# A change to a kernel

A Trainium2 kernel in Tile for eight cores. Each change is traced through the code before it is run; then its result is given, and at the end why.

## The inputs

From the reference program:

~~~python
kernel_name = 'mk_hybrid_d1_jaxref_r8_ac2b22'
~~~

The reference program's inputs, by name, type and shape, before any split over the cores:

~~~text
L0_attn_a_x: bfloat16 [4, 512, 128]
L0_attn_a_norm_weight: bfloat16 [128]
L0_attn_a_w_qkv: bfloat16 [384, 128]
L0_attn_a_temperature: bfloat16 [8, 1, 1]
L0_attn_a_w_out: bfloat16 [128, 128]
L0_attn_b_W_qkv: bfloat16 [128, 384]
L0_attn_b_b_qkv: bfloat16 [384]
L0_attn_b_W_proj: bfloat16 [128, 128]
L0_attn_b_b_proj: bfloat16 [128]
L0_ffn_router_w: bfloat16 [8, 128]
L0_ffn_actor_w1: bfloat16 [50, 128]
L0_ffn_actor_b1: bfloat16 [50]
L0_ffn_actor_w2: bfloat16 [6, 50]
L0_ffn_actor_b2: bfloat16 [6]
L0_ffn_gate_w: bfloat16 [8, 336, 128]
L0_ffn_up_w: bfloat16 [8, 336, 128]
L0_ffn_down_w: bfloat16 [8, 128, 336]
~~~

## The kernel

This version passes the check below.

~~~python
import math
from concourse import bass, mybir
from concourse.masks import make_identity
from concourse.replica_groups import *
from concourse.libnrt import *
dt = mybir.dt
A = mybir.AluOpType
F = mybir.ActivationFunctionType
AX = mybir.AxisListType
BF, H16, F32 = dt.bfloat16, dt.float16, dt.float32
GRP = [list(range(8))]
NEG = -1e30
SC = 8 ** -0.5
T1, T2, T3, T4 = -math.log(9.0), -math.log(3.0), math.log(0.85 / 0.15), math.log(19.0)
GS = 2.0 ** -9
def input_shard_spec():
    c8 = ("core_a", "core_b", "hbm")
    return {
        "L0_attn_a_x": (("core_a", "core_b"), None, None),
        "L0_ffn_gate_w": (c8, None, None),
        "L0_ffn_up_w": (c8, None, None),
        "L0_ffn_down_w": (c8, None, None),
    }
def popc(m):
    return bin(m).count("1")
WARM = {}
class Filled:
    def __init__(self, eng):
        self.eng, self.n, self.src = eng, 0, None
    def ahead(self):
        for _ in range(WARM.get(self.n, 0) if self.src else 0):
            ps, a = self.src
            self.eng.matmul(ps[:], lhsT=a[:], rhs=a[:], start=True, stop=True)
        self.n += 1
    def matmul(self, *a, **k):
        self.ahead()
        return self.eng.matmul(*a, **k)
    def transpose(self, *a, **k):
        self.ahead()
        return self.eng.transpose(*a, **k)
class Turn:
    def __init__(self, pool, n):
        self.pool, self.n, self.k = pool, n, 0
    def tile(self, shape, d, name):
        self.k += 1
        return self.pool.tile(shape, d, name=f"{name}{self.k % self.n}")
def kernel(tc, ins, outs):
    nc = tc.nc
    V, S, P, T = nc.vector, nc.scalar, nc.gpsimd, Filled(nc.tensor)
    xin = ins["L0_attn_a_x"]
    out = outs[0]
    ET = mybir.EngineType
    with tc.sbuf_pool(name="c", bufs=1) as c, tc.sbuf_pool(name="w", bufs=2) as w, \
            tc.psum_pool(name="pt", bufs=1) as pt, tc.psum_pool(name="pg", bufs=1) as pg, \
            tc.psum_pool(name="pu", bufs=1) as pu, \
            tc.psum_pool(name="pw", bufs=1) as pw, \
            tc.manual_schedule(engines={ET.PE, ET.Activation, ET.DVE, ET.Pool}):
        pt, pg, pu = Turn(pt, 3), Turn(pg, 2), Turn(pu, 2)
        def sb(shape, d, name):
            return c.tile(shape, d, name=name)
        x4 = sb([128, 4, 128], BF, "x4")
        gw = sb([112, 3, 128], BF, "gw")
        uw = sb([112, 3, 128], BF, "uw")
        dw = sb([128, 336], BF, "dw")
        wqkv = sb([128, 3, 128], BF, "wqkv")
        nwb = sb([128, 1], BF, "nwb")
        tpb = sb([128, 1], BF, "tpb")
        wo = sb([128, 128], BF, "wo")
        w1 = sb([50, 128], BF, "w1")
        rw = sb([8, 128], BF, "rw")
        w2 = sb([6, 50], BF, "w2")
        b1b = sb([128, 1], BF, "b1b")
        b2b = sb([1, 6], BF, "b2b")
        wb = sb([128, 3, 128], BF, "wb")
        wp = sb([128, 128], BF, "wp")
        bq3 = sb([128, 3], BF, "bq3")
        bp = sb([1, 128], BF, "bp")
        b1x = ins["L0_ffn_actor_b1"].rearrange("(p o) -> p o", o=1)
        tp = ins["L0_attn_a_temperature"].rearrange("h a b -> h (a b)")
        L = nc.sync.dma_start
        L(out=x4[:], in_=xin[0].rearrange("(p t) c -> p t c", t=4))
        nc.scalar.dma_start(out=gw[:], in_=ins["L0_ffn_gate_w"][0].rearrange("(p t) h -> p t h", t=3))
        L(out=uw[:], in_=ins["L0_ffn_up_w"][0].rearrange("(p t) h -> p t h", t=3))
        nc.scalar.dma_start(out=wqkv[:], in_=ins["L0_attn_a_w_qkv"].rearrange("(k p) c -> p k c", k=3))
        L(out=dw[:], in_=ins["L0_ffn_down_w"][0])
        L(out=nwb[:], in_=ins["L0_attn_a_norm_weight"].rearrange("(p o) -> p o", o=1))
        L(out=tpb[:], in_=tp.unsqueeze(1).to_broadcast([8, 16, 1]))
        L(out=wo[:], in_=ins["L0_attn_a_w_out"][:, :])
        L(out=w1[:], in_=ins["L0_ffn_actor_w1"][:, :])
        L(out=rw[:], in_=ins["L0_ffn_router_w"][:, :])
        P.memset(b1b[:], 8.0)
        L(out=b1b[0:50], in_=b1x)
        L(out=b1b[64:114], in_=b1x)
        L(out=w2[:], in_=ins["L0_ffn_actor_w2"][:, :])
        L(out=b2b[:], in_=ins["L0_ffn_actor_b2"].rearrange("(o p) -> o p", o=1))
        L(out=wb[:], in_=ins["L0_attn_b_W_qkv"].rearrange("d (k e) -> d k e", k=3))
        L(out=wp[:], in_=ins["L0_attn_b_W_proj"][:, :])
        L(out=bq3[:], in_=ins["L0_attn_b_b_qkv"].rearrange("(k p) -> p k", p=128))
        L(out=bp[:], in_=ins["L0_attn_b_b_proj"].rearrange("(o p) -> o p", o=1))
        hv = nc.vector.partition_id() % 2
        S.preload_act_table_set("natural_log_exp_and_others")
        idb = sb([128, 128], BF, "idb")
        make_identity(nc, idb[:])
        idh = sb([128, 128], H16, "idh")
        onesb = sb([128, 128], BF, "onesb")
        V.memset(onesb[:], 1.0)
        wps = pw.tile([128, 128], F32, name="wps")
        T.src = (wps, onesb)
        eps11 = sb([128, 1], F32, "eps11")
        V.memset(eps11[:], 1e-11)
        nT4 = sb([128, 1], F32, "nT4")
        V.memset(nT4[:], -T4)
        eps5 = sb([128, 1], F32, "eps5")
        V.memset(eps5[:], 1e-5)
        onesh = sb([128, 128], H16, "onesh")
        V.memset(onesh[:], 1.0)
        zrow = sb([1, 256], BF, "zrow")
        V.memset(zrow[:], 0.0)
        mhalf = sb([128, 2], F32, "mhalf")
        V.memset(mhalf[:], -0.5)
        w1p = sb([64, 128], BF, "w1p")
        V.memset(w1p[:], 0.0)
        w2n = sb([8, 64], F32, "w2n")
        V.memset(w2n[:], 0.0)
        b2c = sb([1, 8], F32, "b2c")
        V.memset(b2c[:], -1e4)
        pick = sb([1, 64], F32, "pick")
        V.memset(pick[:], 0.0)
        V.memset(pick[:, 50:51], 1.0 / 16)
        w2f = sb([128, 16], F32, "w2f")
        V.memset(w2f[:], 0.0)
        make_identity(nc, idh[:])
        blk = sb([8, 8, 16], BF, "blk")
        P.memset(blk[:], -NEG)
        P.affine_select(out=blk[:], in_=blk[:], compare_op=A.is_equal, fill=0.0, base=0,
                        pattern=[[-1, 8], [0, 16]], channel_multiplier=1)
        neg = sb([1, 128], BF, "neg")
        P.memset(neg[:], NEG)
        blk1 = sb([8, 128], BF, "blk1")
        P.memset(blk1[:], 1.0)
        P.affine_select(out=blk1[:], in_=blk1[:].rearrange("p (a b) -> p a b", a=8), compare_op=A.is_equal, fill=0.0, base=0,
                        pattern=[[-1, 8], [0, 16]], channel_multiplier=1)
        idf = sb([128, 128], F32, "idf")
        P.tensor_copy(out=idf[:], in_=idb[:])
        tri = sb([128, 2, 8, 8], F32, "tri")
        P.memset(tri[:], 0.0)
        for e in range(1, 8):
            P.memset(tri[:, :, e, 0:e], 1.0)
        after = sb([128, 2, 8, 8], F32, "after")
        for e in range(8):
            P.memset(after[:, :, e, :], (7.0 - e) / 8)
        myg = sb([128, 336], BF, "myg")
        myu = sb([128, 336], BF, "myu")
        myd = sb([112, 3, 128], BF, "myd")
        psg = pt.tile([128, 336], BF, name="tp")
        for t in range(3):
            T.transpose(psg[:, t * 112:(t + 1) * 112], gw[:, t, :], idb[:112, :112])
        psu = pt.tile([128, 336], BF, name="tp")
        for t in range(3):
            T.transpose(psu[:, t * 112:(t + 1) * 112], uw[:, t, :], idb[:112, :112])
        psd = pg.tile([112, 3, 128], BF, name="g")
        dw3 = dw[:].rearrange("h (p t) -> h t p", t=3)
        for t in range(3):
            T.transpose(psd[:, t, :], dw3[:, t, :], idb[:])
        psw = pu.tile([128, 3, 128], BF, name="u")
        for k in range(3):
            T.transpose(psw[:, k, :], wqkv[:, k, :], idb[:])
        mv = sb([128, 4, 2], F32, "mv")
        z = sb([128, 4, 128], H16, "z")
        rs = sb([128, 4], F32, "rs")
        st4 = sb([128, 4, 6], F32, "st4")
        for t in range(4):
            V.bn_stats(out=st4[:, t, :], in_=x4[:, t, :])
        for t in range(4):
            V.bn_aggr(out=mv[:, t, :], in_=st4[:, t, :])
        V.tensor_copy(out=myg[:], in_=psg[:])
        lnv = sb([128, 4], F32, "lnv")
        S.activation(out=lnv[:], in_=mv[:, :, 1], func=F.Ln, scale=1.0 + 1e-6, bias=eps11[:])
        S.activation(out=rs[:], in_=lnv[:], func=F.Exp, scale=-0.5)
        S.copy(out=myu[:], in_=psu[:])
        S.copy(out=myd[:], in_=psd[:])
        for t in range(4):
            V.tensor_scalar(out=z[:, t, :], in0=x4[:, t, :], scalar1=mv[:, t, 0:1], scalar2=rs[:, t:t + 1],
                            op0=A.subtract, op1=A.mult)
        nw = sb([128, 1], F32, "nw")
        P.tensor_copy(out=nw[:], in_=nwb[:])
        etmp = sb([128, 1], F32, "etmp")
        P.tensor_scalar(out=etmp[:], in0=tpb[:], scalar1=math.log(1.0 / GS), scalar2=None, op0=A.add)
        allg = sb([128, 8, 336], BF, "allg")
        allu = sb([128, 8, 336], BF, "allu")
        alld = sb([112, 8, 384], BF, "alld")
        with tc.collective(replica_groups=GRP, shared_outs=[allg[:], allu[:], alld[:]], sems=3) as cc:
            i1 = cc.remote_dma_broadcast_einops(allg[:], myg[:], remote_sem=cc.sems[0], repeat="R p f -> S p R f")
            P.tensor_copy(out=w1p[0:50, :], in_=w1[:])
            b1f = sb([128, 1], F32, "b1f")
            P.tensor_copy(out=b1f[:], in_=b1b[:])
            P.tensor_scalar(out=w2n[0:6, 0:50], in0=w2[:], scalar1=0.5, scalar2=None, op0=A.mult)
            P.tensor_copy(out=b2c[:, 0:6], in_=b2b[:])
            allx = [sb([128, 8, 128], BF, f"allx_{j}") for j in range(2)]
            for j in range(2):
                P.memset(allx[j][:], 0.0)
            idm = sb([128, 4, 128], BF, "idm")
            for i, cf in enumerate((2.0, 7.0, 5.0, 2.5)):
                P.tensor_scalar(out=idm[:, i, :], in0=idb[:], scalar1=cf, scalar2=None, op0=A.mult)
            bqb = sb([128, 2, 128], BF, "bqb")
            P.tensor_copy(out=bqb[:, 0, :], in_=bq3[:, 0:1].to_broadcast([128, 128]))
            P.tensor_copy(out=bqb[:, 1, :], in_=bq3[:, 2:3].to_broadcast([128, 128]))
            i2 = cc.remote_dma_broadcast_einops(allu[:], myu[:], remote_sem=cc.sems[1], repeat="R p f -> S p R f")
            i3 = cc.remote_dma_broadcast_einops(alld[:], myd[:].rearrange("p t h -> p (t h)"), remote_sem=cc.sems[2], repeat="R p f -> S p R f")
            cc.wait_inc(cc.sems[0], i1, acquire=[allg[:]])
            cc.wait_inc(cc.sems[1], i2, acquire=[allu[:]])
            cc.wait_inc(cc.sems[2], i3, acquire=[alld[:]])
        wT = sb([128, 3, 128], H16, "wT")
        wqkT = wT[:, 0:2, :].rearrange("p k o -> p (k o)")
        S.activation(out=wT[:], in_=psw[:], func=F.Copy, scale=nw[:])
        G = pg.tile([128, 128], F32, name="g")
        for t in range(4):
            T.matmul(G[:], lhsT=z[:, t, :], rhs=z[:, t, :], start=(t == 0), stop=(t == 3))
        zo = sb([128, 2, 128], H16, "zo")
        V.tensor_copy(out=zo[:].unsqueeze(2), in_=z[:].rearrange("p (j h) c -> p j h c", h=2)[:, :, bass.ds(hv, 1), :])
        Gs = sb([128, 128], H16, "Gs")
        V.tensor_scalar(out=Gs[:], in0=G[:], scalar1=GS, scalar2=None, op0=A.mult)
        xo = sb([128, 2, 128], BF, "xo")
        V.tensor_copy(out=xo[:].unsqueeze(2), in_=x4[:].rearrange("p (j h) c -> p j h c", h=2)[:, :, bass.ds(hv, 1), :])
        pso = pt.tile([128, 128], BF, name="tp")
        T.transpose(pso[:], wo[:], idb[:])
        pszo = pt.tile([128, 256], H16, name="tp")
        for j in range(2):
            T.transpose(pszo[:, j * 128:(j + 1) * 128], zo[:, j, :], idh[:])
        GW = pu.tile([128, 256], F32, name="u")
        T.matmul(GW[:], lhsT=Gs[:], rhs=wqkT, start=True, stop=True)
        zoT = sb([128, 256], H16, "zoT")
        S.copy(out=zoT[:], in_=pszo[:])
        prod = sb([128, 256], H16, "prod")
        V.tensor_tensor(out=prod[:], in0=GW[:], in1=wqkT, op=A.mult)
        gwk = sb([128, 128], H16, "gwk")
        S.copy(out=gwk[:], in_=GW[:, 128:256])
        NR = pg.tile([128, 130], F32, name="g")
        T.matmul(NR[:, 0:128], lhsT=onesh[:], rhs=prod[:, 128:256], start=True, stop=True)
        T.matmul(NR[:, 128:129], lhsT=prod[:, 0:128], rhs=onesh[:, 0:1], start=True, stop=True)
        SS = pu.tile([128, 128], F32, name="u")
        T.matmul(SS[:], lhsT=neg[:], rhs=onesb[0:1, :], start=True, stop=False)
        T.matmul(SS[:], lhsT=blk1[:], rhs=blk[:].rearrange("p a b -> p (a b)"), start=False, stop=False)
        T.matmul(SS[:], lhsT=wT[:, 0, :], rhs=gwk[:], start=False, stop=True)
        nrm = sb([128, 130], F32, "nrm")
        V.tensor_scalar(out=nrm[:, 0:129], in0=NR[:, 0:129], scalar1=1e-24 * GS, scalar2=None, op0=A.max)
        psv = pt.tile([128, 256], F32, name="tp")
        T.matmul(psv[:], lhsT=wT[:, 2, :], rhs=zoT[:], start=True, stop=True)
        S.activation(out=nrm[:, 0:129], in_=nrm[:, 0:129], func=F.Ln, scale=1.0 / GS)
        rk = sb([128, 128], F32, "rk")
        rq = sb([128, 1], F32, "rq")
        S.activation(out=rk[:], in_=nrm[:, 0:128], func=F.Exp, scale=-0.5)
        S.activation(out=rq[:], in_=nrm[:, 128:129], func=F.Exp, scale=-0.5, bias=etmp[:])
        woT = sb([128, 128], H16, "woT")
        S.copy(out=woT[:], in_=pso[:])
        lg = sb([128, 128], F32, "lg")
        mx = sb([128, 1], F32, "mx")
        V.tensor_tensor_reduce(out=lg[:], in0=SS[:], in1=rk[:], scale=1.0, scalar=-3e38, op0=A.mult, op1=A.max, accum_out=mx[:])
        nmx = sb([128, 1], F32, "nmx")
        V.tensor_scalar(out=nmx[:], in0=mx[:], scalar1=rq[:], scalar2=-1.0, op0=A.mult, op1=A.mult)
        at = sb([128, 128], F32, "at")
        sm = sb([128, 1], F32, "sm")
        vT = sb([128, 256], H16, "vT")
        S.copy(out=vT[:], in_=psv[:])
        S.activation(out=at[:], in_=lg[:], func=F.Exp, bias=nmx[:], scale=rq[:], accum_out=sm[:])
        psr = pt.tile([128, 72], BF, name="tp")
        T.transpose(psr[:, 0:64], w1p[:], idb[:64, :64])
        T.transpose(psr[:, 64:72], rw[:], idb[:8, :8])
        rwT = sb([128, 72], BF, "rwT")
        V.tensor_copy(out=rwT[:], in_=psr[:])
        V.reciprocal(out=sm[:], in_=sm[:])
        ath = sb([128, 128], H16, "ath")
        V.tensor_scalar(out=ath[:], in0=at[:], scalar1=sm[:], scalar2=None, op0=A.mult)
        ps2 = pt.tile([128, 8], F32, name="tp")
        for o in (0, 64):
            T.matmul(ps2[o:o + 64, :], lhsT=w2n[:], rhs=idf[0:8, 0:8], start=True, stop=False)
            T.matmul(ps2[o:o + 64, :], lhsT=pick[:], rhs=b2c[:], start=False, stop=True)
        V.tensor_copy(out=w2f[0:64, 0:8], in_=ps2[0:64, :])
        V.tensor_copy(out=w2f[64:128, 8:16], in_=ps2[64:128, :])
        Bp = pg.tile([128, 128], F32, name="g")
        T.matmul(Bp[:], lhsT=ath[:], rhs=woT[:], start=True, stop=True)
        Bh = sb([128, 128], H16, "Bh")
        V.tensor_copy(out=Bh[:], in_=Bp[:])
        x1 = [sb([128, 128], F32, f"x1_{j}") for j in range(2)]
        Y = [pu.tile([128, 128], F32, name="u") for _ in range(2)]
        for j in range(2):
            T.matmul(Y[j][:], lhsT=vT[:, j * 128:(j + 1) * 128], rhs=Bh[:], start=True, stop=True)
        def ln_rstd(x, n, j, act=False):
            m = sb([128, 2], F32, f"mv{n}{j}")
            st = sb([128, 6], F32, f"bst{n}{j}")
            v = sb([128, 1], F32, f"ve{n}{j}")
            r = sb([128, 1], F32, f"r{n}{j}")
            V.bn_stats(out=st[:], in_=x[:])
            V.bn_aggr(out=m[:], in_=st[:])
            if act:
                S.activation(out=v[:], in_=m[:, 1:2], func=F.Ln, bias=eps5[:])
                S.activation(out=r[:], in_=v[:], func=F.Exp, scale=-0.5)
            else:
                V.tensor_scalar(out=v[:], in0=m[:, 1:2], scalar1=1e-5, scalar2=None, op0=A.add)
                P.tensor_tensor(out=r[:], in0=v[:], in1=mhalf[:, 0:1], op=A.pow)
            return m, r
        def norm(out, x, mr):
            V.tensor_scalar(out=out[:], in0=x[:], scalar1=mr[0][:, 0:1], scalar2=mr[1][:], op0=A.subtract, op1=A.mult)
        BL = [(e, t) for e in range(8) for t in range(3)]
        class FFN:
            def __init__(f, n):
                f.n = n
                f.zf, f.zT, f.zL, f.psz = [None] * 2, [None] * 2, [None] * 2, [None] * 2
                f.g, f.u, f.uc, f.s = [[[None] * 6, [None] * 6] for _ in range(4)]
                f.h = [[None] * 6, [None] * 6]
                f.y = [[None] * 4, [None] * 4]
                f.pr = [[None] * 3, [None] * 3]
                f.O = [None] * 2
            def znorm(f, x, mr, j):
                f.zf_norm(x, mr, j)
                f.zt(j)
            def zf_norm(f, x, mr, j):
                f.zf[j] = sb([128, 128], F32, f"zf{f.n}{j}")
                norm(f.zf[j], x, mr)
            def zt(f, j):
                f.psz[j] = pt.tile([128, 128], F32, name="tp") if f.n == 1 else pg.tile([128, 128], F32, name="g")
                T.transpose(f.psz[j][:], f.zf[j][:], idf[:])
            def zevac(f, j):
                f.zT[j] = sb([128, 128], H16, f"zT{f.n}{j}")
                V.tensor_copy(out=f.zT[j][:], in_=f.psz[j][:])
            def zlow(f, j):
                f.zL[j] = sb([128, 128], H16, f"zL{f.n}{j}")
                V.tensor_tensor(out=f.zL[j][:], in0=f.psz[j][:], in1=f.zT[j][:], op=A.subtract)
            def gate(f, j, q):
                f.g[j][q] = pg.tile([128, 4, 128], F32, name="g")
                for i, (e, t) in enumerate(BL[4 * q:4 * q + 4]):
                    T.matmul(f.g[j][q][0:112, i, :], lhsT=allg[:, e, t * 112:(t + 1) * 112], rhs=f.zT[j][:], start=True, stop=True)
            def silu(f, j, q):
                f.s[j][q] = w.tile([112, 4, 128], H16, name=f"s{j}{q}")
                S.activation(out=f.s[j][q][:], in_=f.g[j][q][0:112], func=F.Silu)
            def up(f, j, q):
                f.u[j][q] = pu.tile([128, 4, 128], F32, name="u")
                for i, (e, t) in enumerate(BL[4 * q:4 * q + 4]):
                    T.matmul(f.u[j][q][0:112, i, :], lhsT=allu[:, e, t * 112:(t + 1) * 112], rhs=f.zT[j][:], start=True, stop=True)
            def uevac(f, j, q):
                f.uc[j][q] = w.tile([112, 4, 128], H16, name=f"uc{j}{q}")
                S.copy(out=f.uc[j][q][:], in_=f.u[j][q][0:112])
            def mul(f, j, q, eng, u):
                f.h[j][q] = w.tile([112, 4, 128], H16, name=f"h{j}{q}")
                eng.tensor_tensor(out=f.h[j][q][:], in0=f.s[j][q][:], in1=u, op=A.mult)
            def router(f):
                f.R = pg.tile([128, 144], F32, name="g")
                for j in range(2):
                    for src, a, b in ((f.zT[j], True, False), (f.zL[j], False, True)):
                        T.matmul(f.R[j * 64:(j + 1) * 64, 16:144], lhsT=rwT[:, 0:64], rhs=src[:], start=a, stop=b)
                for j in range(2):
                    for src, a, b in ((f.zT[j], True, False), (f.zL[j], False, True)):
                        T.matmul(f.R[:, j * 8:(j + 1) * 8], lhsT=src[:], rhs=rwT[:, 64:72], start=a, stop=b)
            def klm(f):
                f.KL = pg.tile([128, 2, 8], F32, name="g")
                T.matmul(f.KL[:].rearrange("p j k -> p (j k)"), lhsT=f.ge[:], rhs=w2f[:], start=True, stop=True)
            def router_steps(f):
                t = lambda n, sh, d=F32: w.tile(sh, d, name=n)
                f.a1, f.a2, f.th, f.ge = [t(n, [128, 128]) for n in ("a1", "a2", "th", "ge")]
                f.lgt, f.dd, f.den, f.ex, f.kx, f.km, f.rank = [t(n, [128, 2, 8]) for n in ("lgt", "dd", "den", "ex", "kx", "km", "rank")]
                f.lm, f.es, f.kf = [t(n, [128, 2]) for n in ("lm", "es", "kf")]
                f.ki = t("ki", [128, 2, 8], dt.uint32)
                f.cmp, f.cmq = t("cmp", [128, 2, 8, 8]), t("cmq", [128, 2, 8, 8])
                f.sc = sb([128, 2, 8], F32, f"sc{f.n}")
                bc = lambda x: x[:].unsqueeze(2).to_broadcast([128, 2, 8])
                other = f.lgt[:].unsqueeze(2).to_broadcast([128, 2, 8, 8])
                mine = f.lgt[:].unsqueeze(3).to_broadcast([128, 2, 8, 8])
                two = lambda g: [g(j) for j in range(2)]
                return {
                    "Rm": f.router,
                    "r1": lambda: V.tensor_scalar(out=f.a1[:], in0=f.R[:, 16:144], scalar1=b1f[:], scalar2=None, op0=A.add),
                    "r2": lambda: V.tensor_copy(out=f.lgt[:], in_=f.R[:, 0:16].rearrange("p (a b) -> p a b", a=2)),
                    "r3": lambda: V.tensor_tensor(out=f.a2[:], in0=f.a1[:], in1=f.a1[:], op=A.mult),
                    "r4": lambda: V.tensor_tensor(out=f.cmp[:], in0=other, in1=mine, op=A.is_ge),
                    "q1": lambda: P.tensor_tensor(out=f.cmp[:], in0=f.cmp[:], in1=tri[:], op=A.mult),
                    "q2": lambda: P.tensor_tensor(out=f.cmq[:], in0=f.cmp[:], in1=f.cmp[:].rearrange("p a e g -> p a g e"), op=A.subtract),
                    "q3": lambda: P.tensor_tensor(out=f.cmq[:], in0=f.cmq[:], in1=after[:], op=A.add),
                    "r5": lambda: V.reduce_max(out=f.lm[:], in_=f.lgt[:], axis=AX.X),
                    "r6": lambda: V.scalar_tensor_tensor(out=f.a2[:], in0=f.a2[:], scalar=1.0 / 0.044715, in1=f.a1[:], op0=A.add, op1=A.mult),
                    "r7": lambda: V.tensor_tensor(out=f.dd[:], in0=f.lgt[:], in1=bc(f.lm), op=A.subtract),
                    "t1": lambda: S.activation(out=f.th[:], in_=f.a2[:], func=F.Tanh, scale=0.044715 * math.sqrt(2.0 / math.pi)),
                    "t2": lambda: S.activation(out=f.dd[:], in_=f.dd[:], func=F.Tanh, scale=0.5),
                    "r8": lambda: V.scalar_tensor_tensor(out=f.ge[:], in0=f.th[:], scalar=1.0, in1=f.a1[:], op0=A.add, op1=A.mult),
                    "r9": lambda: V.tensor_scalar(out=f.den[:], in0=f.dd[:], scalar1=-1.0, scalar2=1.0, op0=A.mult, op1=A.add),
                    "r10": lambda: V.reciprocal(out=f.den[:], in_=f.den[:]),
                    "r11": lambda: V.scalar_tensor_tensor(out=f.ex[:], in0=f.dd[:], scalar=1.0, in1=f.den[:], op0=A.add, op1=A.mult),
                    "Kl": f.klm,
                    "r12": lambda: V.reduce_sum(out=f.es[:], in_=f.ex[:], axis=AX.X),
                    "r13": lambda: V.tensor_scalar(out=f.kx[:], in0=f.KL[:], scalar1=30.0, scalar2=-30.0, op0=A.min, op1=A.max),
                    "r14": lambda: V.reciprocal(out=f.es[:], in_=f.es[:]),
                    "r15": lambda: two(lambda j: V.max(out=f.km[:, j, :], in_=f.kx[:, j, :])),
                    "r16": lambda: two(lambda j: V.max_index(out=f.ki[:, j, :], in_max=f.km[:, j, :], in_values=f.kx[:, j, :])),
                    "r17": lambda: V.tensor_tensor(out=f.ex[:], in0=f.ex[:], in1=bc(f.es), op=A.mult),
                    "r18": lambda: V.tensor_copy(out=f.kf[:], in_=f.ki[:, :, 0]),
                    "r19": lambda: V.reduce_sum(out=f.rank[:], in_=f.cmq[:], axis=AX.X),
                    "r20": lambda: two(lambda j: V.scalar_tensor_tensor(out=f.sc[:, j, :], in0=f.rank[:, j, :], scalar=f.kf[:, j:j + 1],
                                                                       in1=f.ex[:, j, :], op0=A.is_le, op1=A.mult)),
                }
            GR = (((0, 4), (4, 8)), ((0, 4), (4, 6), (6, 7), (7, 8)))
            def down(f, j, q, part=(0, 4)):
                for i, (e, t) in enumerate(BL[4 * q:4 * q + 4]):
                    if not part[0] <= i < part[1]:
                        continue
                    k = next(i for i, (a, b) in enumerate(f.GR[j]) if a <= e < b)
                    a, b = f.GR[j][k]
                    if t == 0 and e == a:
                        f.y[j][k] = (pt, pt, pg, pu)[k].tile([128, b - a, 128], F32, name=("tp", "tp", "g", "u")[k])
                    T.matmul(f.y[j][k][:, e - a, :], lhsT=f.h[j][q][:, i, :], rhs=alld[:, e, t * 128:(t + 1) * 128],
                             start=(t == 0), stop=(t == 2))
            def weigh(f, j, k):
                a, b = f.GR[j][k]
                n = b - a
                f.pr[j][k] = w.tile([128, n, 128], H16, name=f"pr{k}")
                V.tensor_tensor(out=f.pr[j][k][:], in0=f.y[j][k][:], in1=f.sc[:, j, a:b].unsqueeze(2).to_broadcast([128, n, 128]), op=A.mult)
            def add(f, j, k):
                a, b = f.GR[j][k]
                if k == 0:
                    f.O[j] = pt.tile([128, 128], F32, name="tp")
                for i in range(b - a):
                    T.matmul(f.O[j][:], lhsT=idh[:], rhs=f.pr[j][k][:, i, :], start=(k == 0 and i == 0), stop=(k == 1 and i == b - a - 1))
            def act_weigh(f, e):
                if e == 4:
                    f.pr[1][1] = w.tile([128, 2, 128], H16, name="pr11")
                S.mul(out=f.pr[1][1][:, e - 4, :], in_=f.y[1][1][:, e - 4, :], mul=f.sc[:, 1, e:e + 1])
            def act_add(f, e):
                T.matmul(f.O[1][:], lhsT=idh[:], rhs=f.pr[1][1][:, e - 4, :], start=False, stop=(e == 5))
            def run(f, steps, hooks, xs, outs):
                xp = [None, None]
                def x_add(j):
                    xp[j] = outs[0] if j == 0 else w.tile([128, 128], F32, name="xo7")
                    V.tensor_tensor(out=xp[j][:], in0=xs[j][:], in1=f.O[j][:], op=A.add)
                def x_expert(e):
                    o = outs[1] if e == 7 else xp[1]
                    V.scalar_tensor_tensor(out=o[:], in0=f.y[1][e - 4][:, 0, :], scalar=f.sc[:, 1, e:e + 1], in1=xp[1][:], op0=A.mult, op1=A.add)
                ops = {"G": f.gate, "S": f.silu, "U": f.up, "C": f.uevac, "D": lambda j, q: f.down(j, q, (0, 1) if (j, q) == (1, 5) else (0, 4)), "Q": lambda j, q: f.down(j, q, (1, 4)), "W": f.weigh, "A": f.add, "E": f.zevac, "L": f.zlow,
                       "X": x_add, "z": x_expert, "w": f.act_weigh, "a": f.act_add,
                       "H": lambda j, q: f.mul(j, q, V, f.u[j][q][0:112]), "h": lambda j, q: f.mul(j, q, V, f.uc[j][q][:]),
                       "p": lambda j, q: f.mul(j, q, P, f.uc[j][q][:])}
                hooks = {**f.router_steps(), **hooks}
                for st in steps.split():
                    if st in hooks:
                        hooks[st]()
                    else:
                        ops[st[0]](*map(int, st[1:]))
        S.preload_act_table_set("silu_and_others")
        mrs = []
        for j in range(2):
            V.tensor_tensor(out=x1[j][:], in0=Y[j][:], in1=xo[:, j, :], op=A.add)
            mrs.append(ln_rstd(x1[j], "a", j))
        mr0, mr1 = mrs
        wbT = sb([128, 3, 128], BF, "wbT")
        AV = sb([128, 2, 128], H16, "AV")
        ub = sb([128, 3], F32, "ub")
        wqbk = sb([128, 1], H16, "wqbk")
        bvp = sb([128, 128], F32, "bvp")
        psb = pt.tile([128, 3, 128], BF, name="tp")
        for k in range(3):
            T.transpose(psb[:, k, :], wb[:, k, :], idb[:])
        S.copy(out=wbT[:], in_=psb[:])
        psF = pt.tile([128, 388], F32, name="tp")
        psA = psF[:, 132:388].rearrange("p (a b) -> p a b", a=2)
        T.matmul(psA[:, 0, :], lhsT=wbT[:, 0, :], rhs=wbT[:, 1, :], start=True, stop=True)
        T.matmul(psA[:, 1, :], lhsT=wbT[:, 2, :], rhs=wp[:], start=True, stop=True)
        psB = psF[:, 0:132]
        T.matmul(psB[:, 0:1], lhsT=wbT[:, 1, :], rhs=bq3[:, 0:1], start=True, stop=True)
        T.matmul(psB[:, 1:2], lhsT=wbT[:, 0, :], rhs=bq3[:, 1:2], start=True, stop=True)
        T.matmul(psB[:, 2:3], lhsT=bqb[:, 0, :], rhs=bq3[:, 1:2], start=True, stop=True)
        T.matmul(psB[:, 4:132], lhsT=bqb[:, 1, :], rhs=wp[:], start=True, stop=False)
        T.matmul(psB[:, 4:132], lhsT=onesb[0:1, :], rhs=bp[:], start=False, stop=True)
        f1 = FFN(1)
        f1.znorm(x1[0], mr0, 0)
        f1.znorm(x1[1], mr1, 1)
        S.copy(out=AV[:], in_=psA)
        S.copy(out=ub[:], in_=psB[:, 0:3])
        S.copy(out=wqbk[:], in_=psB[:, 1:2])
        S.copy(out=bvp[:], in_=psB[:, 4:132])
        x2 = [sb([128, 128], F32, f"x2_{j}") for j in range(2)]
        x2b = [sb([128, 128], F32, f"x2b_{j}") for j in range(2)]
        z3 = [sb([128, 128], H16, f"z3_{j}") for j in range(2)]
        zb = [sb([128, 128], H16, f"zb_{j}") for j in range(2)]
        zp = [sb([128, 128], H16, f"zp_{j}") for j in range(2)]
        qa = [sb([128, 128], H16, f"qa_{j}") for j in range(2)]
        cs8 = [sb([128, 1], F32, f"cs8_{j}") for j in range(2)]
        vv = sb([128, 4, 128], H16, "vv")
        xx = [sb([128, 4, 128], H16, f"xx_{j}") for j in range(2)]
        mrb = [None, None]
        def b_zt(j):
            f1.zps[j] = pg.tile([128, 128], H16, name="g")
            T.transpose(f1.zps[j][:], z3[j][:], idh[:])
        def b_x(j):
            with tc.collective(replica_groups=GRP, shared_outs=[zp[j][:]], sems=1, alternate_barrier_sems=True) as cc:
                for arm in tc.SwitchCoreId([ET.Pool], n=128):
                    me = arm.logical % 8
                    base = arm.logical - me
                    tgt = logical_to_physical_core_id(base + (me ^ 1))
                    pa = PhysicalAddress.from_phys(tgt, node_id=arm.pa.node_id)
                    mk = get_dma_mask_from_physical(arm.pa.phys, pa.phys)
                    cc.remote_dma(zp[j][:], zb[j][:], remote_sem=cc.sems[0], pid=pa.pnc, routing_id=pa.rid, dma_engine_mask=mk)
                cc.wait_inc(cc.sems[0], popc(mk), acquire=[zp[j][:]])
        f1.zps, f1.qps = [None] * 2, [None] * 2
        def ln_steps(x, n, j, pre):
            m = sb([128, 2], F32, f"mv{n}{j}")
            st = sb([128, 6], F32, f"bst{n}{j}")
            v = sb([128, 1], F32, f"ve{n}{j}")
            r = sb([128, 1], F32, f"r{n}{j}")
            return (m, r), {
                pre + "1": lambda: V.bn_stats(out=st[:], in_=x[:]),
                pre + "2": lambda: V.bn_aggr(out=m[:], in_=st[:]),
                pre + "3": lambda: V.tensor_scalar(out=v[:], in0=m[:, 1:2], scalar1=1e-5, scalar2=None, op0=A.add),
                pre + "4": lambda: P.tensor_tensor(out=r[:], in0=v[:], in1=mhalf[:, 0:1], op=A.pow),
            }
        def b_q(j):
            ps = pg.tile([128, 132], F32, name="g")
            T.matmul(ps[:, 0:128], lhsT=AV[:, 0, :], rhs=zb[j][:], start=True, stop=True)
            T.matmul(ps[:, 128:129], lhsT=zb[j][:], rhs=wqbk[:], start=True, stop=True)
            f1.qps[j] = ps
        def b_qs(j):
            S.activation(out=qa[j][:], in_=f1.qps[j][:, 0:128], func=F.Identity, bias=ub[:, 0:1])
        def b_qc(j):
            ps = f1.qps[j]
            V.tensor_scalar(out=cs8[j][:], in0=ps[:, 128:129], scalar1=ub[:, 2:3], scalar2=SC, op0=A.add, op1=A.mult)
        vps = [None] * 4
        def b_v(t, zz):
            vps[t] = pg.tile([128, 128], F32, name="g")
            T.matmul(vps[t][:], lhsT=zz[:], rhs=AV[:, 1, :], start=True, stop=True)
        def b_ve(t):
            S.copy(out=vv[:, t, :], in_=vps[t][:])
        PART = {"A": (0, 3), "B": (3, 4)}
        TH = ((T1, A.is_ge, 0.5, 0), (T2, A.is_ge, 0.0, 1), (T3, A.is_gt, 0.0, 2), (T4, A.is_gt, 0.0, 2))
        sp, ind, mp = {}, {}, {}
        x3 = [sb([128, 128], F32, f"x3_{j}") for j in range(2)]
        ff = [sb([128, 4, 128], F32, f"ff_{j}") for j in range(2)]
        fm = [sb([128, 2], F32, f"fm_{j}") for j in range(2)]
        pe = [sb([128, 4, 128], H16, f"pe_{j}") for j in range(2)]
        pT = [sb([128, 4, 128], H16, f"pT_{j}") for j in range(2)]
        ss = [sb([128, 1], F32, f"ss_{j}") for j in range(2)]
        pps, acs = [None] * 2, [None] * 2
        def b_s(j, p):
            a, b = PART[p]
            sp[j, p] = pg.tile([128, b - a, 128], F32, name="g")
            for t in range(a, b):
                T.matmul(sp[j, p][:, t - a, :], lhsT=qa[j][:], rhs=(zb if t % 2 == 0 else zp)[t // 2][:], start=True, stop=True)
        def b_k(j, p):
            a, b = PART[p]
            S.activation(out=xx[j][:, a:b, :], in_=sp[j, p][:], func=F.Identity, scale=SC, bias=cs8[j][:])
        def b_ind(j, p):
            a, b = PART[p]
            for i, (th, op, ad, im) in enumerate(TH[:3 if p == "A" else 4]):
                ind[j, p, i] = w.tile([128, b - a, 128], BF, name=f"ind{i}{p}")
                V.tensor_scalar(out=ind[j, p, i][:], in0=xx[j][:, a:b, :], scalar1=th, scalar2=ad + (1.25 if p == "A" and i == 0 else 0.0),
                                op0=op, op1=A.add)
        def b_sign(j):
            ind[j, "A", 3] = w.tile([128, 3, 128], BF, name="sign")
            S.activation(out=ind[j, "A", 3][:], in_=xx[j][:, 0:3, :], func=F.Sign, bias=nT4[:])
        def b_mm(j, p):
            a, b = PART[p]
            mp[j, p] = pu.tile([128, b - a, 128], F32, name="u") if p == "A" else pt.tile([128, b - a, 128], F32, name="tp")
            for i, (th, op, ad, im) in enumerate(TH):
                T.matmul(mp[j, p][:], lhsT=idm[:, 3 if (p, i) == ("A", 3) else im, :], rhs=ind[j, p, i][:], start=(i == 0), stop=(i == 3))
        def b_f(j, p):
            a, b = PART[p]
            V.tensor_tensor_reduce(out=ff[j][:, a:b, :], in0=mp[j, p][:], in1=xx[j][:, a:b, :], scale=1.0,
                                   scalar=-3e38 if p == "A" else fm[j][:, 0:1], op0=A.mult, op1=A.max,
                                   accum_out=fm[j][:, 0:1] if p == "A" else fm[j][:, 1:2])
        def b_max(j):
            V.tensor_scalar(out=fm[j][:, 1:2], in0=fm[j][:, 1:2], scalar1=-0.1, scalar2=None, op0=A.mult)
        def b_e(j):
            S.activation(out=pe[j][:], in_=ff[j][:], func=F.Exp, scale=0.1, bias=fm[j][:, 1:2], accum_out=ss[j][:])
        def b_t(j):
            pps[j] = pt.tile([128, 4, 128], H16, name="tp")
            for t in range(4):
                T.transpose(pps[j][:, t, :], pe[j][:, t, :], idh[:])
        def b_te(j):
            V.tensor_copy(out=pT[j][:], in_=pps[j][:])
            V.reciprocal(out=ss[j][:], in_=ss[j][:])
        def b_out(j):
            acs[j] = pt.tile([128, 128], F32, name="tp")
            for t in range(4):
                T.matmul(acs[j][:], lhsT=pT[j][:, t, :], rhs=vv[:, t, :], start=(t == 0), stop=(t == 3))
        def b_oe(j):
            V.scalar_tensor_tensor(out=x3[j][:], in0=acs[j][:], scalar=ss[j][:], in1=x2b[j][:], op0=A.mult, op1=A.add)
        f2 = FFN(2)
        mrb[0], lnb = ln_steps(x2[0], "b", 0, "B")
        mrb[1], ln1 = ln_steps(x2[1], "b", 1, "b")
        m20, ln2 = ln_steps(x3[0], "f2", 0, "n")
        l1, l1f = sb([128, 1], F32, "l1"), sb([128, 1], F32, "l1f")
        steps = {f"J{j}A": (lambda j=j: b_sign(j)) for j in range(2)}
        for j in range(2):
            for p in "AB":
                for k, fn in (("S", b_s), ("K", b_k), ("I", b_ind), ("M", b_mm), ("F", b_f)):
                    steps[f"{k}{j}{p}"] = lambda j=j, p=p, fn=fn: fn(j, p)
            for k, fn in (("V", b_max), ("e", b_e), ("T", b_t), ("Y", b_te), ("O", b_out), ("o", b_oe)):
                steps[f"{k}{j}"] = lambda j=j, fn=fn: fn(j)
        for t, zz in enumerate((zb[0], zp[0], zb[1], zp[1])):
            steps[f"Bv{t or ''}"] = lambda t=t, zz=zz: b_v(t, zz)
            steps[f"Bw{t or ''}"] = lambda t=t: b_ve(t)
        for j, pre in enumerate("Bb"):
            q = "1" if j else ""
            steps[pre + "5"] = lambda j=j: P.tensor_tensor(out=x2b[j][:], in0=x2[j][:], in1=bvp[:], op=A.add)
            steps[pre + "6"] = lambda j=j: norm(z3[j], x2[j], mrb[j])
            steps[pre + "7"] = lambda j=j: b_zt(j)
            steps[pre + "8"] = lambda j=j: V.tensor_copy(out=zb[j][:], in_=f1.zps[j][:])
            steps[pre + "9"] = lambda j=j: b_x(j)
            steps["Bq" + q] = lambda j=j: b_q(j)
            steps["Bs" + q] = lambda j=j: b_qs(j)
            steps["Bc" + q] = lambda j=j: b_qc(j)
        f1.run("E0 L0 G00 E1 G03 L1 U01 S00 U00 C01 Rm H00 S03 U02 r2 r1 G05 C02 r3 G01 S05 r6 U03 r4 U05 r5 t1 q1 H03 G10 S01 "
               "D00 q2 S10 r8 G02 h01 U04 q3 r7 H05 Kl S02 D01 t2 C04 r19 p02 G04 r13 r9 U10 r15 r10 G11 S04 r11 U11 r12 C10 "
               "r14 p04 G12 r17 r16 D02 S11 r18 D03 r20 U12 S12 H11 G13 p10 D04 C12 W00 D05 S13 U13 G14 W01 p12 U14 G15 S14 "
               "H13 A00 S15 A01 H14 D10 D11 X0 D12 D13 B1 B5 D14 B2 B3 U15 W10 B4 w4 H15 w5 A10 a4 pre a5 B6 D15 Q15 X1 B7 z6 "
               "B8 z7 B9 Bv Bq b1 Bw Bs b2 b3a Bc b5 Bv1 b3b b6 Bw1 b7 b8 b9 Bv2 S0A Bw2 K0A Bq1 Bs1 I0A S0B J0A Bc1 K0B S1A "
               "M0A I0B K1A M0B J1A I1A S1B Bv3 F0A K1B M1A Bw3 F0B V0 I1B e0 F1A M1B T0 F1B V1 Y0 e1 O0 T1 o0 Y1 n1 O1 n2 n3 "
               "o1 n4 pr2 n5 n6 ", {
            **lnb, **ln1, **ln2, **steps,
            "b3a": lambda: S.activation(out=l1[:], in_=mrb[1][0][:, 1:2], func=F.Ln, bias=eps5[:]),
            "b3b": lambda: S.activation(out=mrb[1][1][:], in_=l1[:], func=F.Exp, scale=-0.5),
            "n3": lambda: S.activation(out=l1f[:], in_=m20[0][:, 1:2], func=F.Ln, bias=eps5[:]),
            "n4": lambda: S.activation(out=m20[1][:], in_=l1f[:], func=F.Exp, scale=-0.5),
            "pre": lambda: S.preload_act_table_set("natural_log_exp_and_others"),
            "pr2": lambda: S.preload_act_table_set("silu_and_others"),
            "n5": lambda: f2.zf_norm(x3[0], m20, 0), "n6": lambda: f2.zt(0),
        }, x1, x2)
        x4o = [sb([128, 128], BF, f"x4o_{j}") for j in range(2)]
        ov = out.rearrange("b (p j h) c -> p j b (h c)", h=2, j=2)
        def fin(j):
            with tc.collective(replica_groups=GRP, shared_outs=[allx[j][:]], sems=1, alternate_barrier_sems=True) as cc:
                for arm in tc.SwitchCoreId([ET.Pool], n=128):
                    me = arm.logical % 8
                    base = arm.logical - me
                    pa = PhysicalAddress.from_phys(logical_to_physical_core_id(base), node_id=arm.pa.node_id)
                    if me == 0:
                        tot = 0
                        for r in range(1, 8):
                            tot += popc(get_dma_mask_from_physical(logical_to_physical_core_id(base + r), pa.phys))
                        cc.wait_entry_barrier(synchronizes=[allx[j][:]])
                        cc.wait_inc(cc.sems[0], tot, acquire=[allx[j][:]])
                    else:
                        mk = get_dma_mask_from_physical(arm.pa.phys, pa.phys)
                        cc.remote_dma(allx[j][:, me, :], x4o[j][:], remote_sem=cc.sems[0], pid=pa.pnc, routing_id=pa.rid, dma_engine_mask=mk)
            nc.sync.dma_start(out=ov[:, j, 0, 0:128], in_=x4o[j][:])
            ax = allx[j][:].rearrange("p (b h) c -> p b (h c)", h=2)
            nc.sync.dma_start(out=ov[:, j, 1:4], in_=ax[:, 1:4])
            (nc.sync if j == 0 else nc.scalar).dma_start(out=ov[:, j, 0, 128:256], in_=ax[:, 0, 128:256])
        mr1, ln1 = ln_steps(x3[1], "f2", 1, "N")
        f2.run("E0 N1 U02 N2 G00 N3 L0 N4 G01 C02 U00 S00 U01 N5 S01 H00 N6 C01 G02 E1 D00 L1 S02 U12 h01 Rm C12 p02 G03 U04 "
               "r2 r4 U03 S03 r1 D01 r5 C04 G05 q1 r7 r3 D02 r6 t2 q2 S05 U10 H03 G04 q3 C10 G10 r9 r10 D03 S04 r19 U05 r11 "
               "U11 r12 t1 r14 p04 G11 S10 r17 r8 H05 S11 Kl p10 r13 U14 r15 G12 r16 D04 r18 H11 S12 D05 G13 r20 p12 U13 S13 "
               "W01 G14 D10 G15 S14 W00 D11 S15 D12 H13 A00 A01 H14 D13 X0 fin D14 W10 U15 w4 H15 A10 w5 a4 a5 D15 Q15 X1 z6 "
               "z7 ", {
            **ln1,
            "N5": lambda: f2.zf_norm(x3[1], mr1, 1), "N6": lambda: f2.zt(1),
            "fin": lambda: fin(0),
        }, x3, x4o)
        fin(1)
~~~

## The check

Each version is built for the chip and then run in the instruction-level simulator with its race detector on. The run must end, and the outputs must be finite and agree with the reference within bounds. A version can fail by a data race, a semaphore race, a deadlock, NaN or inf, wrong values, a read of memory that it has not written, or a refusal by the build. The simulator fills memory that was never written with NaN and refuses most reads of bytes that still belong to an earlier tile. Tile gives a tile its slot at its first write; tiles of one tag take their slots in the order in which the code first writes them, while other ready work may be reordered; a deadlock over slots is found when the kernel is built.

## Change 1, to the kernel above

~~~diff
--- before.py
+++ after.py
@@ -173,12 +173,11 @@
             V.bn_stats(out=st4[:, t, :], in_=x4[:, t, :])
         for t in range(4):
             V.bn_aggr(out=mv[:, t, :], in_=st4[:, t, :])
-        V.tensor_copy(out=myg[:], in_=psg[:])
         lnv = sb([128, 4], F32, "lnv")
         S.activation(out=lnv[:], in_=mv[:, :, 1], func=F.Ln, scale=1.0 + 1e-6, bias=eps11[:])
         S.activation(out=rs[:], in_=lnv[:], func=F.Exp, scale=-0.5)
+        S.copy(out=myg[:], in_=psg[:])
         S.copy(out=myu[:], in_=psu[:])
-        S.copy(out=myd[:], in_=psd[:])
         for t in range(4):
             V.tensor_scalar(out=z[:, t, :], in0=x4[:, t, :], scalar1=mv[:, t, 0:1], scalar2=rs[:, t:t + 1],
                             op0=A.subtract, op1=A.mult)
@@ -213,6 +212,7 @@
         wT = sb([128, 3, 128], H16, "wT")
         wqkT = wT[:, 0:2, :].rearrange("p k o -> p (k o)")
         S.activation(out=wT[:], in_=psw[:], func=F.Copy, scale=nw[:])
+        S.copy(out=myd[:], in_=psd[:])
         G = pg.tile([128, 128], F32, name="g")
         for t in range(4):
             T.matmul(G[:], lhsT=z[:, t, :], rhs=z[:, t, :], start=(t == 0), stop=(t == 3))
@@ -299,6 +299,17 @@
                 V.tensor_scalar(out=v[:], in0=m[:, 1:2], scalar1=1e-5, scalar2=None, op0=A.add)
                 P.tensor_tensor(out=r[:], in0=v[:], in1=mhalf[:, 0:1], op=A.pow)
             return m, r
+        def ln_steps(x, n, j, pre):
+            m = sb([128, 2], F32, f"mv{n}{j}")
+            st = sb([128, 6], F32, f"bst{n}{j}")
+            v = sb([128, 1], F32, f"ve{n}{j}")
+            r = sb([128, 1], F32, f"r{n}{j}")
+            return (m, r), {
+                pre + "1": lambda: V.bn_stats(out=st[:], in_=x[:]),
+                pre + "2": lambda: V.bn_aggr(out=m[:], in_=st[:]),
+                pre + "3": lambda: V.tensor_scalar(out=v[:], in0=m[:, 1:2], scalar1=1e-5, scalar2=None, op0=A.add),
+                pre + "4": lambda: P.tensor_tensor(out=r[:], in0=v[:], in1=mhalf[:, 0:1], op=A.pow),
+            }
         def norm(out, x, mr):
             V.tensor_scalar(out=out[:], in0=x[:], scalar1=mr[0][:, 0:1], scalar2=mr[1][:], op0=A.subtract, op1=A.mult)
         BL = [(e, t) for e in range(8) for t in range(3)]
@@ -443,11 +454,18 @@
                     else:
                         ops[st[0]](*map(int, st[1:]))
         S.preload_act_table_set("silu_and_others")
-        mrs = []
+        mrs, lna = zip(*[ln_steps(x1[j], "a", j, "a") for j in range(2)])
         for j in range(2):
             V.tensor_tensor(out=x1[j][:], in0=Y[j][:], in1=xo[:, j, :], op=A.add)
-            mrs.append(ln_rstd(x1[j], "a", j))
-        mr0, mr1 = mrs
+            lna[j]["a1"]()
+            lna[j]["a2"]()
+            if j == 0:
+                lna[0]["a3"]()
+                lna[0]["a4"]()
+        f1 = FFN(1)
+        f1.zf_norm(x1[0], mrs[0], 0)
+        lna[1]["a3"]()
+        lna[1]["a4"]()
         wbT = sb([128, 3, 128], BF, "wbT")
         AV = sb([128, 2, 128], H16, "AV")
         ub = sb([128, 3], F32, "ub")
@@ -467,9 +485,7 @@
         T.matmul(psB[:, 2:3], lhsT=bqb[:, 0, :], rhs=bq3[:, 1:2], start=True, stop=True)
         T.matmul(psB[:, 4:132], lhsT=bqb[:, 1, :], rhs=wp[:], start=True, stop=False)
         T.matmul(psB[:, 4:132], lhsT=onesb[0:1, :], rhs=bp[:], start=False, stop=True)
-        f1 = FFN(1)
-        f1.znorm(x1[0], mr0, 0)
-        f1.znorm(x1[1], mr1, 1)
+        f1.zt(0)
         S.copy(out=AV[:], in_=psA)
         S.copy(out=ub[:], in_=psB[:, 0:3])
         S.copy(out=wqbk[:], in_=psB[:, 1:2])
@@ -498,17 +514,6 @@
                     cc.remote_dma(zp[j][:], zb[j][:], remote_sem=cc.sems[0], pid=pa.pnc, routing_id=pa.rid, dma_engine_mask=mk)
                 cc.wait_inc(cc.sems[0], popc(mk), acquire=[zp[j][:]])
         f1.zps, f1.qps = [None] * 2, [None] * 2
-        def ln_steps(x, n, j, pre):
-            m = sb([128, 2], F32, f"mv{n}{j}")
-            st = sb([128, 6], F32, f"bst{n}{j}")
-            v = sb([128, 1], F32, f"ve{n}{j}")
-            r = sb([128, 1], F32, f"r{n}{j}")
-            return (m, r), {
-                pre + "1": lambda: V.bn_stats(out=st[:], in_=x[:]),
-                pre + "2": lambda: V.bn_aggr(out=m[:], in_=st[:]),
-                pre + "3": lambda: V.tensor_scalar(out=v[:], in0=m[:, 1:2], scalar1=1e-5, scalar2=None, op0=A.add),
-                pre + "4": lambda: P.tensor_tensor(out=r[:], in0=v[:], in1=mhalf[:, 0:1], op=A.pow),
-            }
         def b_q(j):
             ps = pg.tile([128, 132], F32, name="g")
             T.matmul(ps[:, 0:128], lhsT=AV[:, 0, :], rhs=zb[j][:], start=True, stop=True)
@@ -604,18 +609,19 @@
             steps["Bq" + q] = lambda j=j: b_q(j)
             steps["Bs" + q] = lambda j=j: b_qs(j)
             steps["Bc" + q] = lambda j=j: b_qc(j)
-        f1.run("E0 L0 G00 E1 G03 L1 U01 S00 U00 C01 Rm H00 S03 U02 r2 r1 G05 C02 r3 G01 S05 r6 U03 r4 U05 r5 t1 q1 H03 G10 S01 "
-               "D00 q2 S10 r8 G02 h01 U04 q3 r7 H05 Kl S02 D01 t2 C04 r19 p02 G04 r13 r9 U10 r15 r10 G11 S04 r11 U11 r12 C10 "
-               "r14 p04 G12 r17 r16 D02 S11 r18 D03 r20 U12 S12 H11 G13 p10 D04 C12 W00 D05 S13 U13 G14 W01 p12 U14 G15 S14 "
-               "H13 A00 S15 A01 H14 D10 D11 X0 D12 D13 B1 B5 D14 B2 B3 U15 W10 B4 w4 H15 w5 A10 a4 pre a5 B6 D15 Q15 X1 B7 z6 "
-               "B8 z7 B9 Bv Bq b1 Bw Bs b2 b3a Bc b5 Bv1 b3b b6 Bw1 b7 b8 b9 Bv2 S0A Bw2 K0A Bq1 Bs1 I0A S0B J0A Bc1 K0B S1A "
-               "M0A I0B K1A M0B J1A I1A S1B Bv3 F0A K1B M1A Bw3 F0B V0 I1B e0 F1A M1B T0 F1B V1 Y0 e1 O0 T1 o0 Y1 n1 O1 n2 n3 "
-               "o1 n4 pr2 n5 n6 ", {
+        f1.run("E0 Za G00 Zb E1 L1 G05 L0 U01 S00 U00 C01 Rm H00 S05 U02 r2 D00 r5 r4 C02 G03 r1 q1 U05 r3 G02 S03 q2 r6 U03 "
+               "H05 S02 G01 q3 H03 t1 p02 G04 S01 U12 r8 S04 h01 Kl U04 r7 C12 r19 G11 r13 r15 t2 D01 C04 r9 U11 r16 r10 G10 "
+               "S11 p04 r11 D02 r18 r12 U10 S10 r14 r17 G14 r20 D03 C10 H11 G12 S14 D04 p10 W00 D05 S12 G13 W01 U14 G15 S13 "
+               "p12 U13 H14 A00 S15 A01 H13 D10 D11 X0 D12 B1 B5 D13 B2 D14 B3 W10 U15 B4 w4 H15 w5 A10 a4 pre a5 B6 D15 Q15 "
+               "X1 B7 z6 B8 z7 B9 Bv Bq b1 Bw Bs b2 b3a Bc b5 Bv1 b3b b6 Bw1 b7 b8 b9 Bq1 S0A Bs1 K0A Bc1 S0B J0A I0A S1A K0B "
+               "M0A K1A I0B J1A I1A M0B S1B Bv2 F0A M1A K1B Bw2 F0B V0 I1B Bv3 e0 F1A M1B Bw3 T0 F1B V1 Y0 e1 O0 T1 o0 Y1 n1 "
+               "O1 n2 n3 o1 n4 pr2 n5 n6 ", {
             **lnb, **ln1, **ln2, **steps,
             "b3a": lambda: S.activation(out=l1[:], in_=mrb[1][0][:, 1:2], func=F.Ln, bias=eps5[:]),
             "b3b": lambda: S.activation(out=mrb[1][1][:], in_=l1[:], func=F.Exp, scale=-0.5),
             "n3": lambda: S.activation(out=l1f[:], in_=m20[0][:, 1:2], func=F.Ln, bias=eps5[:]),
             "n4": lambda: S.activation(out=m20[1][:], in_=l1f[:], func=F.Exp, scale=-0.5),
+            "Za": lambda: f1.zf_norm(x1[1], mrs[1], 1), "Zb": lambda: f1.zt(1),
             "pre": lambda: S.preload_act_table_set("natural_log_exp_and_others"),
             "pr2": lambda: S.preload_act_table_set("silu_and_others"),
             "n5": lambda: f2.zf_norm(x3[0], m20, 0), "n6": lambda: f2.zt(0),
~~~

### Trace

1. The hunks in order.
 a) The VectorE evacuation of `psg` into `myg` becomes `S.copy(out=myg[:], in_=psg[:])` after the two Ln/Exp activations, and `S.copy(out=myd[:], in_=psd[:])` is removed there.
 b) `S.copy(out=myd[:], in_=psd[:])` is added after `S.activation(out=wT[:], ...)`, before `G = pg.tile(...)`. It touches `myd` and the bank of `psd`, tag "g".
 c) `ln_steps` moves up beside `ln_rstd`, text unchanged.
 d) The x1 normalisation uses `ln_steps` with names mva/bsta/vea/ra, `f1 = FFN(1)` moves up, and `zf_norm` of j=0 is called early.
 e) Only `f1.zt(0)` stays after the psB matmuls. `zt(1)` and `zf_norm` of j=1 become steps Zb and Za.
 f) The old `ln_steps` is deleted.
 g) The f1 step string is reordered and Za/Zb are registered.

2. Hunk a, `myg`. ScalarE reads PSUM as bf16 and writes SBUF as bf16. The Trainium skill's PSUM page lets ScalarE read any dtype from PSUM at an element-aligned address, so the operand is legal. The writer of `myg` still stands ahead of `i1 = cc.remote_dma_broadcast_einops(allg[:], myg[:], ...)`. `psg` has tag tp1 (k=1, n=3). The next pt tile on tp1 is k=4, `pszo`, traced after the copy. This closes.

3. Hunks a and b, `myd`. Who writes these bytes before their first read? `myd = sb([112, 3, 128], BF, "myd")` is a bufs=1 tile, and no memset touches it. In the old text its only writer was the ScalarE copy before the norm of z. The diff removes that line and adds the same line after `S.activation(out=wT[:], in_=psw[:], ...)`.

4. Where is the first read? Inside the `with tc.collective(...)` block: `i3 = cc.remote_dma_broadcast_einops(alld[:], myd[:].rearrange("p t h -> p (t h)"), remote_sem=cc.sems[2], ...)`. The block ends with the three `cc.wait_inc` lines. After it come `wT = sb(...)`, `wqkT`, the wT activation, and only then the new copy. The block itself has no line writing `myd`: its body fills w1p, b1f, w2n, b2c, allx, idm and bqb.

5. Can Tile turn the order round, so that the broadcast waits for the copy? Dependencies come from the access history in traced order. When i3 is traced, `myd` has no earlier write, so i3 gets no read-after-write edge. When the copy is traced, it sees i3's earlier read and gets a write-after-read edge, so it must wait for the broadcast to finish reading. The copy is therefore held behind the read on every schedule. The list of manually scheduled engines includes Activation and Pool, which keep the written order too.

6. What does i3 send? It reads 112 partitions × 384 bf16 elements = 768 bytes per partition of a tile with no write before it. A tile gets its slot at its first write, so at i3 `myd` has no written contents, and perhaps no slot yet. Unwritten memory is NaN in the simulator. All eight cores run this line, so every slice of `alld[112, 8, 384]` would come from unwritten bytes. `alld` is the rhs in `down`, so NaN would follow, but the read itself comes first.

7. `psd` and tag "g": `psd` is k=1, slot g1. G is k=2, g0. NR is k=3, g1, written after GW and `prod`, and the moved copy of `psd` is traced before it. The bank is not taken early, so the later copy costs nothing here.

8. Hunks c, d and f. `lna[j]["a1"]` reads x1[j] right after the add that writes it, then a2 follows. For j=0, a3 and a4 run in the loop. For j=1 they run after `f1.zf_norm(x1[0], ...)`. r of j=0 is written by a4 before `zf_norm` reads it, and r of j=1 before Za. In a1 to a4 and `zf_norm`, VectorE and GpSimd use SBUF operands only. The names mva0, mva1 and so on match what `ln_rstd(x, "a", j)` formed, and that is no longer called. This closes.

9. Hunk e, pt order. k counts: psg 1, psu 2, pso 3, pszo 4, psv 5, psr 6, ps2 7, psb 8, psF 9 (tp0), psz0 10 (tp1), psz1 11 (tp2). Zb takes tp2 after psb was read into wbT. In "E0 Za G00 Zb E1 L1 G05 L0", E0 and L0 read tp1, E1 and L1 read tp2, and zf[1] is written by Za before Zb. D00 then takes tp0, whose psF readers stand before the run. D03 takes tp1 after L0. This closes.

10. Hunk g, pg in the f1 run, two slots: G00 a, G05 b, Rm a (S00 done), G03 b (S05 done), G02 a (r2 and r1 done), G01 b (S03 done), G04 a (S02 done), Kl b (S01 done), G11 a (S04 done), G10 b (r13 done). No slot is taken before its last reader.

11. pu: U01, U00, U02 (C01 done), U05 (H00 done), U03 (C02 done), U12 (H05 done), U04 (H03 done), U11 (C12 done). Router: r7 before t2 before r9, r10, r11, r12, r14, r17; r13, r15, r16, r18; r20 after r17, r18 and r19. Bq1 follows b8; S0A and S1A use zb[0], zp[0] and zb[1], all in place by then. Bv3 and Bw3 precede O0. Nothing is out of order here.

12. Weighing. The only fault found is in steps 3 to 6: the broadcast of `myd` is traced ahead of its only writer, and the dependency then runs the wrong way, so it holds on every schedule. NaN in `alld` is only a consequence. No race arises, as the copy is ordered behind the read. The forecast is a read of memory never written.

Verdict before the run: it reads memory that it has not written, or goes out of bounds (chance of passing: 3 in 100).

### Result

The version read memory that it had not written, or went out of bounds.

~~~text
concourse.bass_interp.WorkerFailure: Worker process crashed during simulation: 1 (exit code 1), 3 (exit code 1), 5 (exit code 1), 7 (exit code 1), 8 (exit code 1)
Worker 1 raised RuntimeError: Attempt to read data for sbuf tensor myd_219 (id: 45) accessed memory that's uninitialized
(The other workers' errors are in this exception's `raised`, and on stderr.)
~~~

## Trying a fix

Trace steps 3 to 6 found this fault. The message's `myd_219`, raised by worker 1, is the tile that `i3` broadcasts before `S.copy(out=myd[:], in_=psd[:])` is traced. A repair must supply that write before `i3`; lifting it together with the `wT` activation keeps the change's ScalarE order.

~~~diff
--- before.py
+++ after.py
@@ -186,4 +186,8 @@
         etmp = sb([128, 1], F32, "etmp")
         P.tensor_scalar(out=etmp[:], in0=tpb[:], scalar1=math.log(1.0 / GS), scalar2=None, op0=A.add)
+        wT = sb([128, 3, 128], H16, "wT")
+        wqkT = wT[:, 0:2, :].rearrange("p k o -> p (k o)")
+        S.activation(out=wT[:], in_=psw[:], func=F.Copy, scale=nw[:])
+        S.copy(out=myd[:], in_=psd[:])
         allg = sb([128, 8, 336], BF, "allg")
         allu = sb([128, 8, 336], BF, "allu")
@@ -210,8 +214,4 @@
             cc.wait_inc(cc.sems[1], i2, acquire=[allu[:]])
             cc.wait_inc(cc.sems[2], i3, acquire=[alld[:]])
-        wT = sb([128, 3, 128], H16, "wT")
-        wqkT = wT[:, 0:2, :].rearrange("p k o -> p (k o)")
-        S.activation(out=wT[:], in_=psw[:], func=F.Copy, scale=nw[:])
-        S.copy(out=myd[:], in_=psd[:])
         G = pg.tile([128, 128], F32, name="g")
         for t in range(4):
~~~

The copy now fills all 112 × 384 elements of `myd` before `i3`, which gains a read-after-write edge. The moved activation needs only `psw` and `nw`, both written earlier, and ScalarE waits on nothing inside the collective, so no cycle forms. SBUF and PSUM totals stay the same. The remaining risk is a fault in the reordered f1 string that the early stop hid; a recount of its pg, pu and pt turns finds none. Chance of passing: 90 in 100.

The patched version passed the check.

The run confirms that the read of unwritten bytes is gone and that no second fault showed; it does not prove the reordered f1 string by itself, and the patched version was not run on a chip. The patch cures the fault and keeps the change's ScalarE order. It gives up only the place of the `wT` activation and of the `myd` copy after the collective block. Placing the copy ahead of the `wT` activation would also supply the write, but would drop that order.

## Why change 1 failed

Tile derives dependencies from the order in which accesses are traced, so a send that is traced ahead of the only write of its source has nothing to wait for. In the kernel above, `S.copy(out=myd[:], in_=psd[:])` stood before the `with tc.collective(...)` block, and that place alone protected `i3`.

A chip would be harmed too (not run): the code gives the broadcast no order after the copy, so it sends whatever those SBUF bytes hold to all eight cores, and `down` uses `alld` as its `rhs`.

The trace in hindsight. The forecast was right, and by the real cause. Steps 3 to 6 decided it, and the count of 768 bytes per partition holds.

The slot assignments of step 10 recount correctly against the new string: the router tile `f.R` holds slot a until `r1`, which stands before `G02`, and `S01`, `S04` and `r13` stand before `Kl`, `G11` and `G10`. The patched version passed with that string unchanged.

The result bears out step 6, which put the read itself ahead of any NaN.

To carry over. When the write that fills a buffer is moved later, find every reader that relies on it, a send inside a collective block included, and check that the write is still traced before each of them.
